# A change to a kernel

A Trainium2 kernel in raw Bass. Each change is traced through the code before it is run; then its result is given, and at the end why.

## The inputs

From the reference program:

~~~python
kernel_name = 'mk_lm_tower_d1_tok_ids768_r4_fb9ed2'
~~~

The reference program's inputs, by name, type and shape:

~~~text
x: int32 [32, 128]
mask_BS_i1_0: int32 [32, 128]
fside_BSS_graph: float32 [32, 128, 128]
L0_tok_tok_emb: float32 [30522, 192]
L0_tok_seg_emb: float32 [2, 192]
L0_tok_pos_emb: float32 [128, 192]
L0_tok_dense_w: float32 [192, 192]
L0_tok_dense_b: float32 [192]
L0_tok_ln_gamma: float32 [192]
L0_tok_ln_beta: float32 [192]
L0_attn_Wq: float32 [192, 768]
L0_attn_bq: float32 [768]
L0_attn_Wk: float32 [192, 768]
L0_attn_bk: float32 [768]
L0_attn_Wv: float32 [192, 768]
L0_attn_bv: float32 [768]
L0_attn_Wo: float32 [768, 192]
L0_attn_bo: float32 [192]
L0_ffn_Wr: float32 [8, 192]
L0_ffn_Wi: float32 [8, 768, 192]
L0_ffn_bi: float32 [8, 768]
L0_ffn_Wo: float32 [8, 192, 768]
L0_ffn_bo: float32 [8, 192]
~~~

## The kernel

This version passes the check below. Parts that the changes do not touch are left out, as marked.

~~~python
import concourse.bass as bass
from concourse import mybir
from contextlib import ExitStack
f32 = mybir.dt.float32
f32r = mybir.dt.float32r
bf16 = mybir.dt.bfloat16
i32 = mybir.dt.int32
u32 = mybir.dt.uint32
ALU = mybir.AluOpType
ACT = mybir.ActivationFunctionType
AX = mybir.AxisListType
P = 128
B, S, D = 32, 128, 192
DC = D // 2
NH, HD = 12, 64
A = NH * HD
HALF = 32
BAND = 2 * HALF + 1
G = 4
NG = B // G
SLOT = HALF + S
PITCH = NH * SLOT
HEAD_PAIRS = ((0, 4), (4, 6))
NE, F = 8, 768
# ... lines 25 to 40 stand in the diff
        value = eng.to_reg(value)
        eng.wait_ge(passed, 1)
    if not isinstance(value, int) or value > 0:
        eng.wait_ge(sem, value)
def exists(m):
    return not isinstance(m, int) or 0 <= m < B
def wait_count(eng, sem, value):
# ... lines 48 to 54 stand in the diff
    with ctx:
        def sb(name, shape, dt=f32):
            return ctx.enter_context(nc.sbuf_tensor(name, shape, dt))
        def sem(name):
            return ctx.enter_context(nc.semaphore(name))
        w_split = {m: qkv_split[:, i] for i, m in enumerate("qkv")}
        taken = [0]
        def part(a, b):
            at = taken[0]
# ... lines 64 to 68 left out
        seg0_pos = sb("seg0_pos", [P, D])
# ... lines 70 to 74 left out
        before = sb("before", [P, P], bf16)
        ones_bf = sb("ones_bf", [P, P], bf16)
        expert_i = sb("expert_i", [P, NE], i32)
        tile_i = sb("tile_i", [P, TILES], i32)
        step_i = sb("step_i", [P, STEPS], i32)
        token_i = sb("token_i", [P, B], i32)
        token_no = sb("token_no", [P, B])
        minus_half = sb("minus_half", [P, 1])
# ... lines 83 to 89 stand in the diff
        graph = [sb(f"graph{k}", [P, S]) for k in range(G)]
        seg_part = [sb(f"seg_part{k}", [P, D]) for k in range(2)]
        seg_pos = [sb(f"seg_pos{k}", [P, D]) for k in range(2)]
        emb = [sb(f"emb{k}", [P, D]) for k in range(2)]
        aggT = sb("aggT", [DC + 1, 2, S])
# ... lines 95 to 107 left out
        x_cat = [sb(f"x_cat{k}", [P, 4, P]) for k in range(2)]
        h_res = sb("h_res", [P, B, D])
        xT = sb("xT", [P, 4, G * S], f32r)
        qT, kT = part(A // P, G * S), part(A // P, G * S)
        score = [part(NH, S) for k in range(2)]
        up_raw = part(1, F)[:, 0, :]
        prob = [part(NH, S) for k in range(3)]
# ... lines 115 to 121 stand in the diff
        band_max0 = [sb(f"band_max0_{k}", [P, NH]) for k in range(2)]
        e_zero = [sb(f"e_zero{k}", [P, NH]) for k in range(2)]
# ... lines 124 to 129 left out
        h2 = [sb(f"h2_{k}", [P, D]) for k in range(2)]
        stats2 = sb("stats2", [P, 6])
        mv2 = sb("mv2", [P, 2])
        ve2 = sb("ve2", [P, 1])
        rstd2 = sb("rstd2", [P, 1])
        row_a = [sb(f"row_a{k}", [P, ROW]) for k in range(2)]
        row_b = [sb(f"row_b{k}", [P, ROW]) for k in range(2)]
# ... lines 137 to 145 left out
        e_gap = sb("e_gap", [P, 1])
        one_e = sb("one_e", [P, 1])
# ... lines 148 to 166 left out
        ps_probT = [ctx.enter_context(nc.psum_tensor(f"ps_probT{i}", [P, 512], f32)) for i in range(2)]
        ps_o = ctx.enter_context(nc.psum_tensor("ps_o", [P, 1024], f32))
        ps_a = ctx.enter_context(nc.psum_tensor("ps_a", [P, 512], f32))
        ps_x = ctx.enter_context(nc.psum_tensor("ps_x", [P, 512], f32))
# ... lines 171 to 178 left out
        ps_x2T = ps_agg
# ... lines 180 to 185 left out
        w_in = {m: sem(f"w{m}_in") for m in "qkv"}
        pad_zero = sem("pad_zero")
        setup_pool = sem("setup_pool")
# ... lines 189 to 199 stand in the diff
        wv_lo = sem("wv_lo")
# ... lines 201 to 203 left out
        seg_done = sem("seg_done")
        emb_done = sem("emb_done")
# ... lines 206 to 216 left out
        x_lo = sem("x_lo")
# ... lines 218 to 221 left out
        v_mm = [sem("v_mm_low"), sem("v_mm_high")]
        v_ev = [sem("v_ev_low"), sem("v_ev_high")]
        score_mm = sem("score_mm")
        score_ev = sem("score_ev")
        shear_out = sem("shear_out")
# ... lines 227 to 232 left out
        probT_mm = sem("probT_mm")
        probT_ev = sem("probT_ev")
        probT2_ev = sem("probT2_ev")
        oT_mm = sem("oT_mm")
        oT_ev = sem("oT_ev")
        rowb_x = sem("rowb_x")
# ... lines 239 to 248 left out
        placed = sem("placed")
        rank_free = sem("rank_free")
        row_done = sem("row_done")
# ... lines 252 to 272 left out
        def _(sp):
# ... lines 274 to 289 left out
            for m, raw in (("q", qT), ("k", kT), ("v", v)):
                w, flat = dram["w" + m], raw[:].rearrange("p a b -> p (a b)")
                sp.dma_start(flat[:, 0:A], w[0:P]).then_inc(w_in[m], 16)
                sp.dma_start(flat[0:64, A:2 * A], w[P:D]).then_inc(w_in[m], 16)
                sp.dma_start(flat[64:P, A:2 * A], w[0:64]).then_inc(w_in[m], 16)
                sp.dma_start(flat[:, 2 * A:3 * A], w[64:D]).then_inc(w_in[m], 16)
                for p in (64, 96):
                    sp.dma_start(bias_row[m][p:p + 1, :], dram["b" + m].rearrange("(o n) -> o n", o=1)).then_inc(w_in[m], 16)
            sp.dma_start(w_router[:], dram["router"].rearrange("(c p) e -> p c e", p=DC)).then_inc(const_in, 16)
            sp.dma_start(w_o[:], dram["wo"].rearrange("(c p) e -> p c e", p=P)).then_inc(const_in, 16)
            sp.wait_ge(setup_pool, CONSTANTS)
            sp.dma_start(shear[0:P * PITCH].rearrange("(n h m) -> n h m", h=NH, m=SLOT)[:, :, 0:HALF],
# ... lines 302 to 309 stand in the diff
                sp.dma_start(out[bass.ds(m * S, S), :], h2[k % 2][:]).then_inc(out_free[k % 2], 16)
            def shift(c, k):
                wait_apart(sp, setup_pool, score_ev, 2 * c + 2)
                sp.dma_start(shear[0:P * PITCH].rearrange("(n h m) -> n h m", h=NH, m=SLOT)[:, :, HALF:SLOT],
# ... lines 314 to 339 stand in the diff
            def load_up(e):
# ... lines 341 to 343 left out
                elif e == 2:
# ... lines 345 to 363 stand in the diff
                    for k in range(G):
                        wait_apart(sp, setup_pool, agg_mm, n + k + 1)
                        load_graph(n + 4 + k, k)
                for k in range(G):
# ... lines 368 to 375 left out
                        shift(c, k)
# ... lines 377 to 383 stand in the diff
            group(1)
            with sp.Fori(2, NG - 1) as g:
                group(g)
# ... lines 387 to 394 stand in the diff
        def _(pool):
            setup = [0]
            def made(ins):
                setup[0] += 1
                ins.then_inc(setup_pool, 1)
                pool.wait_ge(setup_pool, setup[0])
            made(pool.memset(ids[:, B:B + G], 0))
# ... lines 402 to 447 left out
            def stage_seg(g):
                wait_apart(pool, setup_pool, seg_done, 4 * g + 4)
                pool.tensor_copy(seg4[:], seg_f[:, bass.ds(4 * g + 4, G)]).then_inc(staged, 1)
                wait_apart(pool, setup_pool, staged, 2 * g + 4)
            def stage_ids(g):
                pool.tensor_copy(ids4[:], ids[:, bass.ds(4 * g + 8, G)]).then_inc(staged, 1)
                wait_apart(pool, setup_pool, staged, 2 * g + 5)
            def subtract_max(n, k):
                wait_apart(pool, setup_pool, max_done, 2 * n + 2)
                band = prob[k][:, :, 0:BAND]
# ... lines 458 to 472 stand in the diff
                                            row[k % 2][:], None).then_inc(free[k % 2], 16)
# ... lines 474 to 476 left out
            made(pool.memset(ident[:], 0.0))
            made(pool.affine_select(out=ident[:], in_=ident[:], compare_op=ALU.not_equal, fill=1.0, base=0,
                                    pattern=[[-1, P]], channel_multiplier=1))
            for k in range(2):
                made(pool.memset(x_cat[k][:, 3, :], 0.0))
                made(pool.memset(x_cat[k][:, 3, 64:65], 1.0))
                made(pool.memset(x_cat[k][:, 3, 96:97], 1.0))
            made(pool.iota(expert_i[:], pattern=[[1, NE]], base=0, channel_multiplier=0))
            made(pool.tensor_copy(expert_no[:], expert_i[:]))
            made(pool.iota(token_i[:], pattern=[[S, B]], base=0, channel_multiplier=1))
            made(pool.tensor_copy(token_no[:], token_i[:]))
            made(pool.tensor_scalar(route[:], expert_no[:], float(REGION), None, ALU.mult))
            made(pool.memset(ones_bf[:], 1.0))
            made(pool.memset(before[:], 1.0))
# ... lines 491 to 497 stand in the diff
                    embed(k, k)
# ... lines 499 to 512 left out
            for i, free in enumerate(rowa_free + rowb_free):
                pool.dma_start(rows[NOWHERE + i:NOWHERE + i + 1, 0:P], ident[0:1, :]).then_inc(free, 16)
            pool.iota(tile_i[:], pattern=[[1, TILES]], base=0, channel_multiplier=0).then_inc(later, 1)
            pool.iota(step_i[:], pattern=[[P, STEPS]], base=0, channel_multiplier=0).then_inc(later, 1)
            pool.memset(filler[:], 0.0).then_inc(later, 1)
            pool.wait_ge(later, 3)
# ... lines 519 to 525 stand in the diff
            pool.tensor_copy(ids4[:], ids[:, G:2 * G]).then_inc(staged, 1)
# ... lines 527 to 590 left out
        def _(act):
# ... lines 592 to 599 left out
            def x_t(a, k):
                act.wait_ge(xt_mm, a + 1)
                act.activation(xT[:, :, k * S:(k + 1) * S], ps_x[:].rearrange("p (c s) -> p c s", s=S),
                               ACT.Copy).then_inc(xt_ev, 1)
            def high(m, raw):
                act.wait_ge(w_in[m], 16 * 6)
                act.activation(w_split[m][:, 0:3, :].rearrange("p c n -> p (c n)"),
                               raw[:].rearrange("p a b -> p (a b)")[:, 0:3 * A], ACT.Copy).then_inc(w_hi, 1)
                act.wait_ge(setup_dve, 4)
                for p in (64, 96):
                    act.activation(w_split[m][p:p + 1, 4, :], bias_row[m][p:p + 1, :], ACT.Copy).then_inc(w_hi, 1)
# ... lines 611 to 632 left out
            def prob_t(n, k, u):
                act.wait_ge(probT_mm, 3 * n + u + 1)
                act.activation(probT[:, 4 * u:4 * u + 4, :], ps_probT[(3 * k + u) % 2][:].rearrange("p (h s) -> p h s", s=S),
                               ACT.Copy).then_inc(probT2_ev, 1)
            def fill(n, k):
                act.wait_ge(norm_done, 5 * n + 4)
# ... lines 639 to 649 stand in the diff
                act.activation(oT[:, c0:c1, :], ps_oT[:, c0:c1, :], ACT.Copy).then_inc(oT_ev, 1)
            def x2_t(n):
                act.wait_ge(x2T_mm, n + 1)
                act.activation(x2T[:], ps_x2T, ACT.Copy).then_inc(x2T_ev, 1)
            def exp_gap(n):
                act.wait_ge(choice, 8 * n + 8)
                act.activation(e_gap[:], gap[:], ACT.Exp).then_inc(e_gap_done, 1)
            act.wait_ge(setup_pool, EARLY)
# ... lines 658 to 733 left out
        def _(dve):
# ... lines 735 to 750 left out
            def x_parts(a, k):
# ... lines 752 to 754 left out
                cat = x_cat[k % 2][:].rearrange("p c s -> p (c s)")
# ... lines 756 to 791 left out
            def residual2(n, k):
# ... lines 793 to 795 left out
                dve.tensor_tensor(h2[k % 2][:], ps_attn, h_res[:, bass.ds(n, 1), :].rearrange("p o d -> p (o d)"),
                                  ALU.add).then_inc(h2_done, 1)
                dve.wait_ge(h2_done, 3 * n + 1)
                dve.bn_stats(stats2[:], h2[k % 2][:]).then_inc(h2_done, 1)
                wait_apart(dve, setup_pool, h2_done, 3 * n + 2)
                dve.bn_aggr(mv2[:], stats2[:]).then_inc(h2_done, 1)
# ... lines 802 to 808 stand in the diff
                dve.tensor_copy(logits[:], ps_logits).then_inc(choice, 1)
# ... lines 810 to 821 left out
            def place(n, k):
# ... lines 823 to 827 left out
                dve.tensor_tensor(pick1[:], where[:], is_1[:], ALU.mult).then_inc(placed, 1)
                dve.tensor_tensor(pick2[:], where[:], is_2[:], ALU.mult).then_inc(placed, 1)
                dve.wait_ge(placed, 9 * n + 3)
                dve.tensor_reduce(pos_f[:, 0:1], pick1[:], AX.X, ALU.add).then_inc(placed, 1)
                dve.tensor_reduce(pos_f[:, 1:2], pick2[:], AX.X, ALU.add).then_inc(placed, 1)
                dve.wait_ge(placed, 9 * n + 5)
                dve.wait_ge(rowb_free[k % 2], 8 * (n - k) + 16 * (k // 2) + 16)
                dve.tensor_copy(pos[k % 2][:], pos_f[:]).then_inc(placed, 1)
# ... lines 836 to 844 stand in the diff
            dve.memset(aggT[DC:DC + 1], 1.0).then_inc(setup_dve, 1)
# ... lines 846 to 945 left out
        def _(pe):
# ... lines 947 to 962 left out
            def turn_x(a, k, c=None):
                pe.wait_ge(x_lo, a + 1)
                wait_count(pe, xt_ev, a)
                if c is not None:
                    pe.wait_ge(v_ev[1], c + 1)
                    if exists(c - 4):
                        pe.wait_ge(choice, 8 * c - 31)
                for c in range(4):
                    mm = pe.transpose(ps_x[:, c * S:(c + 1) * S], x_cat[k % 2][:, c, :], ident[:])
                mm.then_inc(xt_mm, 1)
# ... lines 973 to 985 left out
            def values(n, k, half):
                for i, (cx, cw) in enumerate(TERMS):
                    mm = pe.matmul(ps_v[half][:, 0:A // 2], xT[:, cx, k * S:(k + 1) * S],
# ... lines 989 to 1001 left out
            def scores(g, k, u):
# ... lines 1003 to 1009 left out
                for i in range(i0, i1):
                    for o in range(2):
                        mm = pe.matmul(ps_score[:, o, i - i0, :], qT[64 * o:64 * o + 64, i, k * S:(k + 1) * S],
                                       kT[64 * o:64 * o + 64, i, k * S:(k + 1) * S], start=True, stop=True)
                mm.then_inc(score_mm, 1)
            def turn_prob(n, k, u):
# ... lines 1016 to 1023 left out
                for h in range(4 * u, 4 * u + 4):
                    mm = pe.transpose(ps_probT[i % 2][:, (h % 4) * S:(h % 4 + 1) * S], prob[k][:, h, :], ident[:])
                mm.then_inc(probT_mm, 1)
            def weigh(n, k, u):
                if u == 0:
                    pe.wait_ge(probT_ev, n + 1)
                else:
                    pe.wait_ge(probT2_ev, 2 * n + u)
                if u == 0:
                    pe.wait_ge(v_ev[0], n + 1)
                    pe.wait_ge(v_ev[1], n + 1)
                if u == 2:
                    wait_count(pe, h2_done, 3 * n - 2)
                for h in range(4 * u, 4 * u + 4):
                    r = 64 * (h % 2)
                    mm = pe.matmul(ps_oT[r:r + 64, h // 2, :], v[:, k, h * HD:(h + 1) * HD], probT[:, h, :],
                                   start=True, stop=True)
                if u:
                    mm.then_inc(oT_mm, 1)
            def output(n):
                pe.wait_ge(oT_ev, 2 * n + 2)
                for c in range(A // P):
                    mm = pe.matmul(ps_attn, oT[:, c, :], w_o[:, c, :], start=c == 0, stop=c == A // P - 1)
                mm.then_inc(attn_mm, 1)
            def turn_x2(n, k, mixed):
                pe.wait_ge(x2_done, n + 1)
                pe.wait_ge(h0_done, 3 * mixed - 2)
# ... lines 1051 to 1057 stand in the diff
                pe.wait_ge(xt_ev, turned)
# ... lines 1059 to 1061 left out
                for c in range(2):
                    mm = pe.matmul(ps_logits, x2T[:, c, :], w_router[:, c, :], start=c == 0, stop=c == 1)
                mm.then_inc(logit_mm, 1)
# ... lines 1065 to 1139 left out
            with pe.Fori(2, NG - 1) as g:
                group(g)
            group(NG - 1)
# ... lines 1143 to 1149 stand in the diff
        def sb(name, shape, dt=f32):
# ... lines 1151 to 1164 stand in the diff
        yw = [sb(f"yw{k}", [P, D]) for k in range(2)]
        token = [sb(f"token{k}", [P, 1], i32) for k in range(2)]
        ps_xT = ctx.enter_context(nc.psum_tensor("ps_xT", [P, 512], f32))
# ... lines 1168 to 1184 stand in the diff
        hT_ev = sem("hT_ev")
        y_mm = sem("y_mm")
# ... lines 1187 to 1363 stand in the diff
                    mm = pe.matmul(ps_y[:, k * 256:k * 256 + D], hT[:, c, :],
# ... lines 1365 to 1391 stand in the diff
            return ctx.enter_context(nc.sbuf_tensor(name, shape, dt))
        shared = [sb("route", [P, NE]), sb("ident", [P, P]), sb("tile_row", [P, TILES]), sb("step", [P, STEPS]),
                  sb("filler", [P, ROW]), sb("row_of", [P, TILES], i32), sb("expert_of", [P, TILES], i32),
                  sb("end_of", [P, NE], i32)]
# ... lines 1396 to 1402 stand in the diff
           L0_tok_dense_b, L0_tok_ln_gamma, L0_tok_ln_beta, L0_attn_Wq, L0_attn_bq, L0_attn_Wk, L0_attn_bk,
# ... lines 1404 to 1412 left out
    arrays = {
# ... lines 1414 to 1418 left out
        "attn_bo": as_is(L0_attn_bo), "router": turned(L0_ffn_Wr, 1, 0), "wi": turned(L0_ffn_Wi, 0, 2, 1),
        "bi": as_is(L0_ffn_bi), "wout": turned(L0_ffn_Wo, 0, 2, 1), "bo": as_is(L0_ffn_bo),
    }
    nc = bacc.Bacc("TRN2", target_bir_lowering=False, num_devices=1)
    dram = {n: nc.dram_tensor(f"in_{n}", a.shape, mb.dt.from_np(a.dtype), kind="ExternalInput").ap()
# ... lines 1424 to 1430 stand in the diff
    return r.results[0]["out_rows"].reshape(B, S, D)
~~~

## The check

Each version is built for the chip and then run in the instruction-level simulator with its race detector on. The run must end, and the outputs must be finite and agree with the reference within bounds. A version can fail by a data race, a semaphore race, a deadlock, NaN or inf, wrong values, a read of memory that it has not written, or a refusal by the build. The simulator fills memory that was never written with NaN and refuses most reads of bytes that still belong to an earlier tile. The race detector takes semaphore waits and drains, with what follows from them, as order. Queue order serves between TensorE's matmuls and transposes, except in the row-tile case below; on another engine it does not order a compute instruction's write after an earlier compute instruction's read, whatever the distance. It also counts as data races, when nothing orders them, two engines on one PSUM bank and 32-partition quadrant, reads included; two matmuls from different row tiles of one tiling mode into one bank and quadrant; and two Pool instructions in which different Q7 cores both read or both write the same 16 partitions, the cores being counted from each operand's start partition. A wait on an engine's compute instruction covers its earlier compute instructions. Most reads of SBUF or PSUM bytes last written under another tensor's name are refused, padding included.

## Change 1, to the kernel above

~~~diff
--- before.py
+++ after.py
@@ -25,16 +25,18 @@
 FC = F // P
 T = B * S
 REGION = T + P
-LOAD_AT = (30, 31, 32, 33, 34, 35)
-EARLY_EXPERTS = len(LOAD_AT)
+LOAD_AT = (30, 31, 32, 33, 33, 34, 34, 35)
 ROW = D + 2
 NOWHERE = NE * REGION
 TILES = (2 * T + NE * (P - 1)) // P
 NO_TOKEN = 2 * T
 STEPS = T // P
-EARLY, CONSTANTS = 6, 24
+EARLY, CONSTANTS = 6, 23
 KC = 5
-ROOM = (NE - 3) * KC * F
+KU = 4
+PARTS = 2 + 5
+ROOM = 25 * F
+UP_TERMS = ((0, 0, P), (1, 1, P), (2, 0, P), (0, 2, P), (3, 3, 66))
 TERMS = ((0, 0), (1, 1), (2, 2), (0, 3), (3, 4))
 def wait_apart(eng, passed, sem, value):
     if not isinstance(value, int):
@@ -48,7 +50,7 @@
     if not isinstance(value, int) or value > 0:
         eng.wait_ge(sem, value)
 def attention_block(nc, dram, shared):
-    route, ident, tile_row, step, filler, row_of, expert_of, end_of, w_in_all, qkv_split, room = shared
+    route, ident, tile_row, step, filler, row_of, expert_of, end_of, w_in_all, weights_in, qkv_split, room = shared
     x_ids, mask, graphT = dram["ids"], dram["mask"], dram["graphT"]
     out, shear, rows = dram["out"], dram["shear"], dram["rows"]
     ctx = ExitStack()
@@ -83,7 +85,7 @@
         ids = sb("ids", [P, B + G], i32)
         seg_i = sb("seg_i", [P, B + G], i32)
         seg_f = sb("seg_f", [P, B + G])
-        up_hi = sb("up_hi", [DC + 1, F], f32r)
+        up_hi = sb("up_hi", [P, F], f32r)
         ids4 = sb("ids4", [P, G], i32)
         seg4 = sb("seg4", [P, G])
         tok = [sb(f"tok{k}", [P, D]) for k in range(G)]
@@ -115,7 +117,6 @@
         v = part(G, A)
         prob.append(part(NH, S))
         assert taken[0] == ROOM
-        zeros = prob[3][:].rearrange("p (o h) s -> p o (h s)", o=2)[:, 0, :]
         bias_row = {m: s_[:].rearrange("p (o h) s -> p o (h s)", o=2)[:, o, :]
                     for m, s_, o in (("q", score[0], 0), ("k", score[0], 1), ("v", score[1], 0))}
         band_max = sb("band_max", [P, NH])
@@ -189,11 +190,9 @@
         setup_dve = sem("setup_dve")
         later = sem("later")
         plan = sem("plan")
-        zeros_out = sem("zeros_out")
         raw_in = sem("raw_in")
         raw_hi_done = sem("raw_hi_done")
         raw_lo_done = sem("raw_lo_done")
-        w_in_done = sem("w_in_done")
         split_out = sem("split_out")
         w_hi = sem("w_hi")
         w_lo = sem("w_lo")
@@ -302,8 +301,6 @@
                          prob[0][:, :, 0:HALF]).then_inc(pad_zero, 16)
             sp.dma_start(shear[P * PITCH:P * PITCH + HALF].rearrange("(o m) -> o m", o=1),
                          prob[0][0:1, 0, 0:HALF]).then_inc(pad_zero, 16)
-            sp.dma_start(dram["w_up"][:, 4, 64:P, :].rearrange("e p f -> p e f"),
-                         zeros[0:64].unsqueeze(1).broadcast_to([64, NE, F])).then_inc(zeros_out, 16)
             sp.wait_ge(pad_zero, 32)
             def store_h2(m, k):
                 wait_apart(sp, setup_pool, h2_done, 3 * m + 1)
@@ -314,26 +311,25 @@
                              score[k % 2][:]).then_inc(shear_out, 16)
                 wait_apart(sp, setup_pool, shear_out, 16 * c + 16)
                 wait_apart(sp, setup_pool, probT_mm, 3 * c - 9)
-                if isinstance(c, int) and c == 3:
-                    sp.wait_ge(zeros_out, 16)
                 sp.dma_start(prob[k][:, :, 0:BAND],
                              bass.AP(shear.tensor, 0, [[PITCH + 1, P], [SLOT, NH], [1, BAND]])).then_inc(band_in, 16)
             def load_raw(e, c):
-                value = 176 * e + 64 * c
+                value = 16 * PARTS * e + 32 * c
                 if not isinstance(value, int) or value > 0:
                     wait_apart(sp, setup_pool, split_out, value)
-                sp.dma_start(up_raw[0:DC], dram["wi"][bass.ds(e, 1), c * DC:(c + 1) * DC, :].rearrange("o p f -> (o p) f")
+                rows_ = (P, 64)[c]
+                sp.dma_start(up_raw[0:rows_], dram["wi"][bass.ds(e, 1), c * P:c * P + rows_, :].rearrange("o p f -> (o p) f")
                              ).then_inc(raw_in, 16)
                 if c:
-                    sp.dma_start(up_raw[DC:DC + 1], dram["bi"][bass.ds(e, 1), :]).then_inc(raw_in, 16)
+                    sp.dma_start(up_raw[64:65], dram["bi"][bass.ds(e, 1), :]).then_inc(raw_in, 16)
             def store_split(e, c):
                 wait_apart(sp, setup_pool, raw_lo_done, 2 * e + c + 1)
                 hi, lo = up_hi, up_raw
                 if c == 0:
-                    parts = ((hi, 0, 96, 0, 0), (hi, 0, 64, 1, 64), (hi, 64, 96, 2, 0), (lo, 0, 96, 3, 0))
+                    parts = ((hi, 0, P, 0, 0), (lo, 0, P, 2, 0))
                 else:
-                    parts = ((hi, 0, 32, 0, 96), (hi, 32, 96, 1, 0), (hi, 0, 96, 2, 32), (lo, 0, 32, 3, 96),
-                             (lo, 32, 96, 4, 0), (hi, 96, 97, 4, 64), (lo, 96, 97, 4, 96))
+                    parts = ((hi, 0, 64, 1, 0), (hi, 0, 64, 1, 64), (lo, 0, 64, 3, 0), (hi, 64, 65, 3, 64),
+                             (lo, 64, 65, 3, 65))
                 for src, r0, r1, chunk, at in parts:
                     sp.dma_start(dram["w_up"][bass.ds(e, 1), chunk, at:at + r1 - r0, :].rearrange("o p f -> (o p) f"),
                                  src[r0:r1].bitcast(f32)).then_inc(split_out, 16)
@@ -345,19 +341,22 @@
                     for m in range(2):
                         sp.wait_ge(v_mm[m], B)
                 elif e < 5:
+                    sp.wait_ge(v_mm[0], B)
+                    sp.wait_ge(v_mm[1], B)
+                    sp.wait_ge(score_mm, 2 * B)
+                elif e == 5:
                     sp.wait_ge(score_mm, 2 * B)
                     sp.wait_ge(shear_out, 16 * B)
-                elif e == 5:
-                    sp.wait_ge(split_out, 176 * NE)
-                    sp.wait_ge(probT_mm, 3 * (B - 3))
                 elif e == 6:
-                    sp.wait_ge(probT_mm, 3 * (B - 1))
-                    sp.wait_ge(oT_mm, 2 * (B - 3))
+                    sp.wait_ge(shear_out, 16 * B)
+                    sp.wait_ge(split_out, 16 * PARTS * NE)
                 else:
-                    sp.wait_ge(probT_mm, 3 * B)
-                    sp.wait_ge(oT_mm, 2 * B)
-                sp.dma_start(w_in_all[:, e].bitcast(f32), dram["w_up"][e].rearrange("c p f -> p c f")
-                             ).then_inc(w_in_done, 16)
+                    sp.wait_ge(probT_mm, 3 * (B - 2))
+                if e == 0:
+                    sp.wait_ge(split_out, 16 * PARTS * (NE - 2))
+                sp.dma_start(w_in_all[:, e, 0:3].bitcast(f32), dram["w_up"][e, 0:3].rearrange("c p f -> p c f")
+                             ).then_inc(weights_in[e], 16)
+                sp.dma_start(w_in_all[0:66, e, 3].bitcast(f32), dram["w_up"][e, 3, 0:66]).then_inc(weights_in[e], 16)
             def group(g):
                 n = 4 * g
                 if exists(n + 4):
@@ -377,7 +376,7 @@
                     if exists(c) and k % 2 == 0:
                         load_raw(g, k // 2)
                     if isinstance(g, int):
-                        for e in range(EARLY_EXPERTS):
+                        for e in range(NE):
                             if LOAD_AT[e] == c:
                                 load_up(e)
             group(0)
@@ -387,8 +386,7 @@
             group(NG - 1)
             group(NG)
             group(NG + 1)
-            sp.wait_ge(split_out, 176 * NE)
-            sp.wait_ge(w_in_done, 16 * EARLY_EXPERTS)
+            sp.wait_ge(split_out, 16 * PARTS * NE)
             for k in range(2):
                 sp.wait_ge(out_free[k], 16 * (B // 2 + 1))
         @block.gpsimd
@@ -458,15 +456,16 @@
                 pool.tensor_tensor(band, band, all_heads(band_max0[k % 2]), ALU.subtract).then_inc(sub_done, 1)
             def low_raw(e, c):
                 wait_apart(pool, setup_pool, raw_hi_done, 2 * e + c + 1)
-                pool.tensor_tensor(up_raw[0:DC + c].bitcast(f32r), up_raw[0:DC + c], up_hi[0:DC + c].bitcast(f32),
+                n = (P, 65)[c]
+                pool.tensor_tensor(up_raw[0:n].bitcast(f32r), up_raw[0:n], up_hi[0:n].bitcast(f32),
                                    ALU.subtract).then_inc(raw_lo_done, 1)
             def rstd2_(n):
                 rstd(h2_done, 3 * n + 3, mv2, ve2, rstd2, 1e-5, h2_rstd, n)
             def scatter(n, k):
                 wait_apart(pool, setup_pool, placed, 9 * n + 9)
-                pool.tensor_copy(row_a[k % 2][:, D + 1:D + 2], token_no[:, bass.ds(n, 1)]).then_inc(row_done, 1)
+                pool.tensor_copy(row_a[k % 2][:, 1:2], token_no[:, bass.ds(n, 1)]).then_inc(row_done, 1)
                 wait_apart(pool, setup_pool, rowb_x, n + 1)
-                pool.tensor_copy(row_b[k % 2][:, D + 1:D + 2], token_no[:, bass.ds(n, 1)]).then_inc(row_done, 1)
+                pool.tensor_copy(row_b[k % 2][:, 1:2], token_no[:, bass.ds(n, 1)]).then_inc(row_done, 1)
                 wait_apart(pool, setup_pool, row_done, 2 * n + 2)
                 for row, free, c in ((row_a, rowa_free, 0), (row_b, rowb_free, 1)):
                     pool.indirect_dma_start(rows, bass.IndirectOffsetOnAxis(ap=pos[k % 2][:, c:c + 1], axis=0),
@@ -491,7 +490,6 @@
             made(pool.affine_select(out=before[:], in_=before[:], compare_op=ALU.is_ge, fill=0.0, base=-1,
                                     pattern=[[1, P]], channel_multiplier=-1))
             made(pool.memset(prob[0][:, :, 0:HALF], 0.0))
-            made(pool.memset(zeros, 0.0))
             assert setup[0] == CONSTANTS
             for k in range(G + 2):
                 if 2 <= k < G:
@@ -519,7 +517,7 @@
             pool.tensor_copy(tile_no[:], tile_i[:]).then_inc(later, 1)
             pool.tensor_scalar(base[:], expert_no[:], float(REGION), None, ALU.mult).then_inc(later, 1)
             pool.tensor_copy(step[:], step_i[:]).then_inc(later, 1)
-            pool.memset(filler[:, D + 1:D + 2], float(NO_TOKEN)).then_inc(later, 1)
+            pool.memset(filler[:, 1:2], float(NO_TOKEN)).then_inc(later, 1)
             pool.wait_ge(later, 4)
             pool.tensor_scalar(tile_row[:], tile_no[:], float(P), None, ALU.mult).then_inc(later, 1)
             pool.wait_ge(emb_done, 2 * G)
@@ -639,11 +637,12 @@
                 act.activation(prob[k][:, :, BAND:S], all_heads(p_zero, S - BAND), ACT.Copy).then_inc(fill_done, 1)
             def high_raw(e, c):
                 act.wait_ge(raw_in, 48 * e + (16, 48)[c])
-                act.activation(up_hi[0:DC + c], up_raw[0:DC + c], ACT.Copy).then_inc(raw_hi_done, 1)
+                n = (P, 65)[c]
+                act.activation(up_hi[0:n], up_raw[0:n], ACT.Copy).then_inc(raw_hi_done, 1)
             def copy_row(n, k):
                 act.wait_ge(x2_done, n + 1)
                 act.wait_ge(rowb_free[k % 2], 8 * (n - k) + 16 * (k // 2) + 16)
-                act.activation(row_b[k % 2][:, 0:D], row_a[k % 2][:, 0:D], ACT.Copy).then_inc(rowb_x, 1)
+                act.activation(row_b[k % 2][:, 2:ROW], row_a[k % 2][:, 2:ROW], ACT.Copy).then_inc(rowb_x, 1)
             def o_t(n, half):
                 act.wait_ge(oT_mm, 2 * n + half + 1)
                 c0, c1 = ((0, 4), (4, 6))[half]
@@ -802,7 +801,7 @@
             def norm2(n, k):
                 dve.wait_ge(h2_rstd, 2 * n + 2)
                 dve.wait_ge(rowa_free[k % 2], 8 * (n - k) + 16 * (k // 2) + 16)
-                dve.tensor_scalar(row_a[k % 2][:, 0:D], h2[k % 2][:], mv2[:, 0:1], rstd2[:, 0:1],
+                dve.tensor_scalar(row_a[k % 2][:, 2:ROW], h2[k % 2][:], mv2[:, 0:1], rstd2[:, 0:1],
                                   ALU.subtract, ALU.mult).then_inc(x2_done, 1)
             def choose(n):
                 dve.wait_ge(logit_mm, n + 1)
@@ -836,9 +835,9 @@
                 dve.wait_ge(e_gap_done, n + 1)
                 dve.tensor_scalar(one_e[:], e_gap[:], 1.0, None, ALU.add).then_inc(placed, 1)
                 dve.wait_ge(placed, 9 * n + 7)
-                dve.reciprocal(row_a[k % 2][:, D:D + 1], one_e[:]).then_inc(placed, 1)
+                dve.reciprocal(row_a[k % 2][:, 0:1], one_e[:]).then_inc(placed, 1)
                 dve.wait_ge(placed, 9 * n + 8)
-                dve.tensor_tensor(row_b[k % 2][:, D:D + 1], row_a[k % 2][:, D:D + 1], e_gap[:], ALU.mult).then_inc(placed, 1)
+                dve.tensor_tensor(row_b[k % 2][:, 0:1], row_a[k % 2][:, 0:1], e_gap[:], ALU.mult).then_inc(placed, 1)
             dve.sem_inc(rank_free, 1)
             for s_ in out_free:
                 dve.sem_inc(s_, 16)
@@ -1051,7 +1050,7 @@
                 if exists(n + 4):
                     pe.wait_ge(v_ev[0], n + 5)
                 for c in range(2):
-                    mm = pe.transpose(ps_x2T[:, c, :], row_a[k % 2][:, c * DC:(c + 1) * DC], ident[:])
+                    mm = pe.transpose(ps_x2T[:, c, :], row_a[k % 2][:, 2 + c * DC:2 + (c + 1) * DC], ident[:])
                 mm.then_inc(x2T_mm, 1)
             def router(n, turned):
                 pe.wait_ge(x2T_ev, n + 1)
@@ -1143,7 +1142,7 @@
             group(NG)
             group(NG + 1)
 def expert_block(nc, dram, shared):
-    route, ident, tile_row, step, filler, row_of, expert_of, end_of, w_in_all = shared[:9]
+    route, ident, tile_row, step, filler, row_of, expert_of, end_of, w_in, weights_in = shared[:10]
     out, rows = dram["out"], dram["rows"]
     ctx = ExitStack()
     with ctx:
@@ -1151,14 +1150,13 @@
             return ctx.enter_context(nc.sbuf_tensor("ffn_" + name, shape, dt))
         def sem(name):
             return ctx.enter_context(nc.semaphore("ffn_" + name))
-        w_in = w_in_all
         w_out = sb("w_out", [P, NE, FC, D])
         out_b = sb("out_b", [P, NE, D])
         RING = 4
-        x = [sb(f"x{k}", [P, ROW]) for k in range(RING)]
-        tail = [sb(f"tail{k}", [P, ROW - D]) for k in range(RING)]
-        x_cat = [sb(f"x_cat{k}", [P, 4, P]) for k in range(2)]
-        xT = [sb(f"xT{k}", [P, 4, P], f32r) for k in range(2)]
+        AHEAD = 2
+        x = [sb(f"x{k}", [P, ROW + 64]) for k in range(RING)]
+        tail = [sb(f"tail{k}", [P, 2]) for k in range(RING)]
+        xT = [sb(f"xT{k}", [P, 4, P], f32r) for k in range(RING)]
         h = [sb(f"h{k}", [P, F]) for k in range(2)]
         hT = sb("hT", [P, FC, P])
         y = [sb(f"y{k}", [P, D]) for k in range(2)]
@@ -1168,17 +1166,17 @@
         ps_h = [ctx.enter_context(nc.psum_tensor(f"ps_h{k}", [P, 1024], f32)) for k in range(2)]
         ps_hT = ctx.enter_context(nc.psum_tensor("ps_hT", [P, 1024], f32))
         ps_y = ctx.enter_context(nc.psum_tensor("ps_y", [P, 512], f32))
-        weights_in = [sem(f"weights_in{e}") for e in range(NE)]
+        ps_xA = [ps_xT[:, 256 * k:256 * k + P] for k in range(2)]
+        ps_xB = [ps_xT[:, 256 * k + P:256 * k + 2 * P] for k in range(2)]
         w_ready = sem("w_ready")
         b_ready = sem("b_ready")
+        ones_made = sem("ones_made")
+        filled = sem("filled")
+        x_in = [sem(f"x_in{k}") for k in range(RING)]
+        tail_done = sem("tail_done")
+        xT_mm = sem("xT_mm")
         x_hi = sem("x_hi")
         x_lo = sem("x_lo")
-        started = sem("started")
-        made_d = sem("made_d")
-        filled = sem("filled")
-        x_in = [sem(f"x_in{k}") for k in range(RING)]
-        xT_mm = sem("xT_mm")
-        xT_ev = sem("xT_ev")
         h_mm = sem("h_mm")
         gelu_done = sem("gelu_done")
         hT_mm = sem("hT_mm")
@@ -1187,177 +1185,161 @@
         y_done = sem("y_done")
         added = sem("added")
         block = ctx.enter_context(nc.Block())
-        def load_out(e):
-            nc.sync.dma_start(w_out[:, e], dram["wout"][e].rearrange("(c p) n -> p c n", p=P)).then_inc(weights_in[e], 16)
-        def load_in(e):
-            nc.sync.dma_start(w_in[:, e].bitcast(f32), dram["w_up"][e].rearrange("c p f -> p c f")
-                              ).then_inc(weights_in[e], 16)
         def fill_rows(eng, experts):
             for e in experts:
                 at = eng.value_load(end_of[0:1, e:e + 1], min_val=0, max_val=NE * REGION - P)
                 eng.dma_start(rows[bass.ds(at, P), :], filler[:]).then_inc(filled, 16)
         @block.sync
         def _(sp):
-            sp.sem_inc(started, 1)
+            def load_out(e):
+                sp.dma_start(w_out[:, e], dram["wout"][e].rearrange("(c p) n -> p c n", p=P)).then_inc(weights_in[e], 16)
+            def ready(e):
+                sp.wait_ge(weights_in[e], 48)
+                sp.sem_inc(w_ready, 1)
+            def load_x(t):
+                k = t % RING
+                if t >= RING:
+                    sp.wait_ge(xT_mm, t - RING + 1)
+                    sp.wait_ge(tail_done, t - RING + 1)
+                at = sp.value_load(row_of[0:1, t:t + 1], min_val=0, max_val=NOWHERE)
+                sp.dma_start(x[k][:, 0:ROW], rows[bass.ds(at, P), :]).then_inc(x_in[k], 16)
+                sp.dma_start(x[k][:, ROW:ROW + 64], rows[bass.ds(at, P), ROW - 64:ROW]).then_inc(x_in[k], 16)
             fill_rows(sp, range(0, NE, 2))
             load_out(0)
             sp.wait_ge(filled, 16 * (NE + 1))
-            def ready(e):
-                sp.wait_ge(weights_in[e], 16 if e < EARLY_EXPERTS else 32)
-                sp.sem_inc(w_ready, 1)
-            def load(t, k):
-                at = sp.value_load(row_of[0:1, bass.ds(t, 1)], min_val=0, max_val=NOWHERE)
-                sp.dma_start(x[k][:], rows[bass.ds(at, P), :]).then_inc(x_in[k], 16)
-            for k in range(RING):
-                load(k, k)
+            for t in range(RING):
+                load_x(t)
             load_out(1)
             sp.dma_start(out_b[:], bass.AP(dram["bo"].tensor, 0, [[0, P], [D, NE], [1, D]])).then_inc(b_ready, 16)
+            for e in range(2, NE):
+                load_out(e)
             ready(0)
-            for t in range(3):
-                sp.wait_ge(x_lo, 2 * t + 2)
-                load(t + RING, t)
-                load_out(t + 2)
-            for e in range(5, NE):
-                load_out(e)
-            for e in range(EARLY_EXPERTS, NE):
-                load_in(e)
+            for t in range(RING, RING + 2):
+                load_x(t)
             for e in range(1, NE):
                 ready(e)
-            sp.wait_ge(x_lo, 2 * 3 + 2)
-            load(3 + RING, 3)
-            with sp.Fori(1, TILES // RING - 1) as r:
-                for k in range(RING):
-                    t = RING * r + k
-                    wait_apart(sp, started, x_lo, 2 * t + 2)
-                    load(t + RING, k)
-            for t in range(TILES // RING * RING, TILES):
-                sp.wait_ge(x_lo, 2 * (t - RING) + 2)
-                load(t, t % RING)
+            for t in range(RING + 2, TILES):
+                load_x(t)
         @block.gpsimd
         def _(pool):
-            def add(t, k):
-                wait_apart(pool, started, y_done, 3 * t + 3)
+            def add(t):
+                k = t % 2
+                pool.wait_ge(y_done, 3 * t + 3)
                 pool.indirect_dma_start(out, bass.IndirectOffsetOnAxis(ap=token[k][:], axis=0), yw[k][:], None,
                                         bounds_check=T - 1, oob_is_err=False, compute_op=ALU.add).then_inc(added, 16)
-                wait_apart(pool, started, added, 16 * t + 16)
-            with pool.Fori(0, TILES // 2) as r:
-                for k in range(2):
-                    add(2 * r + k, k)
-            add(TILES - 1, (TILES - 1) % 2)
+                pool.wait_ge(added, 16 * t + 16)
+            for t in range(TILES):
+                add(t)
         @block.scalar
         def _(act):
             fill_rows(act, range(1, NE, 2))
             act.dma_start(rows[NOWHERE:NOWHERE + P, :], filler[:]).then_inc(filled, 16)
-            def split(t, k, kx):
-                act.wait_ge(x_in[kx], 16 * (t // RING) + 16 if isinstance(t, int) else 4 * (t - kx) + 16)
-                wait_count(act, xT_mm, t - 1)
-                cat = x_cat[k][:].rearrange("p c s -> p (c s)")
-                act.activation(cat[:, 0:D].bitcast(f32r), x[kx][:, 0:D], ACT.Copy).then_inc(x_hi, 1)
-                act.activation(cat[:, 2 * D:2 * D + 64].bitcast(f32r), x[kx][:, P:D], ACT.Copy).then_inc(x_hi, 1)
-            def x_t(t, k):
+            def high(t):
+                k, b = t % RING, t % 2
                 act.wait_ge(xT_mm, t + 1)
-                act.activation(xT[k][:], ps_xT[:].rearrange("p (c s) -> p c s", s=P), ACT.Copy).then_inc(xT_ev, 1)
-            def gelu(t, k):
+                if t >= RING:
+                    act.wait_ge(h_mm, t - RING + 1)
+                act.activation(xT[k][:, 0:2, :], ps_xT[:, 256 * b:256 * b + 256].rearrange("p (c s) -> p c s", s=P),
+                               ACT.Copy).then_inc(x_hi, 1)
+                act.activation(xT[k][0:64, 3, :], ps_xB[b][0:64], ACT.Copy).then_inc(x_hi, 1)
+            def gelu(t):
                 act.wait_ge(h_mm, t + 1)
-                act.activation(h[k][:], ps_h[k][:, 0:F], ACT.Gelu).then_inc(gelu_done, 1)
-            act.wait_ge(made_d, 4)
-            split(0, 0, 0)
-            split(1, 1, 1)
-            x_t(0, 0)
-            x_t(1, 1)
-            split(2, 0, 2)
-            gelu(0, 0)
-            def turn(t, k, kx):
-                gelu(t, k)
-                x_t(t + 1, 1 - k)
-                split(t + 2, k, kx)
-            with act.Fori(0, (TILES - 3) // 4) as r:
-                for k in range(4):
-                    turn(4 * r + 1 + k, (k + 1) % 2, (k + 3) % 4)
-            for t in range((TILES - 3) // 4 * 4 + 1, TILES - 2):
-                turn(t, t % 2, (t + 2) % 4)
-            gelu(TILES - 2, (TILES - 2) % 2)
-            x_t(TILES - 1, (TILES - 1) % 2)
-            gelu(TILES - 1, (TILES - 1) % 2)
+                if t >= 2:
+                    act.wait_ge(hT_mm, 2 * t - 2)
+                act.activation(h[t % 2][:], ps_h[t % 2][:, 0:F], ACT.Gelu).then_inc(gelu_done, 1)
+            for t in range(AHEAD):
+                high(t)
+            for t in range(TILES):
+                if t + AHEAD < TILES:
+                    high(t + AHEAD)
+                gelu(t)
         @block.vector
         def _(dve):
-            for k in range(2):
-                dve.memset(x_cat[k][:, 3, 64:P], 0.0).then_inc(made_d, 1)
-                dve.wait_ge(made_d, 2 * k + 1)
-                dve.memset(x_cat[k][:, 3, 64:P:32], 1.0).then_inc(made_d, 1)
-            def low(t, k, kx):
+            for k in range(RING):
+                dve.memset(xT[k][64:66, 3, :].bitcast(f32), 1.0).then_inc(ones_made, 1)
+            def keep_tail(t):
+                k = t % RING
+                dve.wait_ge(x_in[k], 32 * (t // RING) + 32)
+                if t >= RING:
+                    dve.wait_ge(y_done, 3 * (t - RING) + 3)
+                dve.tensor_copy(tail[k][:], x[k][:, 0:2]).then_inc(tail_done, 1)
+            def low(t):
+                k, b = t % RING, t % 2
                 dve.wait_ge(x_hi, 2 * t + 2)
-                cat = x_cat[k][:].rearrange("p c s -> p (c s)")
-                dve.tensor_tensor(cat[:, D:2 * D], x[kx][:, 0:D], cat[:, 0:D], ALU.subtract).then_inc(x_lo, 1)
-                if not isinstance(t, int) or t >= RING:
-                    dve.wait_ge(y_done, 3 * t + 3 - 3 * RING)
-                dve.tensor_copy(tail[kx][:], x[kx][:, D:ROW]).then_inc(x_lo, 1)
+                dve.tensor_tensor(xT[k][:, 2, :], ps_xA[b], xT[k][:, 0, :].bitcast(f32), ALU.subtract).then_inc(x_lo, 1)
+                dve.tensor_tensor(xT[k][64:P, 1, :], ps_xB[b][64:P], xT[k][64:P, 1, :].bitcast(f32),
+                                  ALU.subtract).then_inc(x_lo, 1)
             def h_t(t):
-                for half in range(2):
+                for half, (c0, c1) in enumerate(((0, 4), (4, 6))):
                     dve.wait_ge(hT_mm, 2 * t + half + 1)
-                    c0, c1 = ((0, 4), (4, 6))[half]
+                    if t:
+                        dve.wait_ge(y_mm, t)
                     dve.tensor_copy(hT[:, c0:c1, :], ps_hT[:, c0 * P:c1 * P].rearrange("p (c s) -> p c s", s=P)).then_inc(hT_ev, 1)
-            def add_bias(t, k):
-                e = dve.value_load(expert_of[0:1, bass.ds(t, 1)], min_val=0, max_val=NE - 1)
+            def add_bias(t):
+                k = t % 2
+                e = dve.value_load(expert_of[0:1, t:t + 1], min_val=0, max_val=NE - 1)
                 dve.wait_ge(y_mm, t + 1)
                 dve.tensor_tensor(y[k][:], ps_y[:, k * 256:k * 256 + D],
                                   out_b[:, bass.ds(e, 1), :].rearrange("p o n -> p (o n)"), ALU.add).then_inc(y_done, 1)
-            def weigh(t, k, kx):
+            def weigh(t):
+                k, kx = t % 2, t % RING
                 dve.wait_ge(y_done, 3 * t + 1)
-                if not isinstance(t, int) or t >= 2:
-                    dve.wait_ge(added, 16 * t - 16)
+                if t >= 2:
+                    dve.wait_ge(added, 16 * (t - 2) + 16)
                 dve.tensor_scalar(yw[k][:], y[k][:], tail[kx][:, 0:1], None, ALU.mult).then_inc(y_done, 1)
                 dve.tensor_copy(token[k][:], tail[kx][:, 1:2]).then_inc(y_done, 1)
-            def turn(t, k):
-                low(t + 2, k % 2, (k + 2) % 4)
-                add_bias(t - 1, (k - 1) % 2)
+            for t in range(AHEAD):
+                keep_tail(t)
+                low(t)
+            dve.wait_ge(b_ready, 16)
+            for t in range(TILES):
+                if t + AHEAD < TILES:
+                    keep_tail(t + AHEAD)
+                if t:
+                    add_bias(t - 1)
+                if t + AHEAD < TILES:
+                    low(t + AHEAD)
                 h_t(t)
-                weigh(t - 1, (k - 1) % 2, (k - 1) % 4)
-            low(0, 0, 0)
-            low(1, 1, 1)
-            dve.wait_ge(b_ready, 16)
-            low(2, 0, 2)
-            h_t(0)
-            for t in range(1, 4):
-                turn(t, t % 4)
-            with dve.Fori(1, (TILES - 2) // 4) as r:
-                for k in range(4):
-                    turn(4 * r + k, k)
-            for t in range((TILES - 2) // 4 * 4, TILES - 2):
-                turn(t, t % 4)
-            for t in range(TILES - 2, TILES):
-                add_bias(t - 1, (t - 1) % 2)
-                h_t(t)
-                weigh(t - 1, (t - 1) % 2, (t - 1) % 4)
-            add_bias(TILES - 1, (TILES - 1) % 2)
-            weigh(TILES - 1, (TILES - 1) % 2, (TILES - 1) % 4)
+                if t:
+                    weigh(t - 1)
+            add_bias(TILES - 1)
+            weigh(TILES - 1)
         @block.tensor
         def _(pe):
-            def turn_x(t, k):
-                pe.wait_ge(x_lo, 2 * t + 1)
-                wait_count(pe, xT_ev, t)
-                for c in range(4):
-                    mm = pe.transpose(ps_xT[:, c * P:(c + 1) * P], x_cat[k][:, c, :], ident[:])
-                mm.then_inc(xT_mm, 1)
+            def turn_x(t):
+                k, b = t % RING, t % 2
+                pe.wait_ge(x_in[k], 32 * (t // RING) + 32)
+                if t >= 2:
+                    pe.wait_ge(x_lo, 2 * (t - 2) + 2)
+                pe.transpose(ps_xA[b], x[k][:, 2:2 + P], ident[:])
+                pe.transpose(ps_xB[b], x[k][:, 2 + P:2 + 2 * P], ident[:]).then_inc(xT_mm, 1)
             def expert(t):
-                return pe.value_load(expert_of[0:1, bass.ds(t, 1)], min_val=0, max_val=NE - 1)
-            def up(t, k, e):
+                return pe.value_load(expert_of[0:1, t:t + 1], min_val=0, max_val=NE - 1)
+            def up(t, e):
+                k = t % RING
                 pe.wait_ge(w_ready, e + 1)
-                pe.wait_ge(xT_ev, t + 1)
+                pe.wait_ge(x_lo, 2 * t + 2)
+                if t >= 2:
+                    pe.wait_ge(gelu_done, t - 1)
                 for c0, c1 in ((0, 512), (512, F)):
-                    for i, (cx, cw) in enumerate(TERMS):
-                        mm = pe.matmul(ps_h[k][:, c0:c1], xT[k][:, cx, :],
-                                       w_in[:, bass.ds(e, 1), cw, c0:c1].rearrange("p o f -> p (o f)"),
-                                       start=i == 0, stop=i == KC - 1)
+                    for i, (cx, cw, n) in enumerate(UP_TERMS):
+                        mm = pe.matmul(ps_h[t % 2][:, c0:c1], xT[k][0:n, cx, :],
+                                       w_in[0:n, bass.ds(e, 1), cw, c0:c1].rearrange("p o f -> p (o f)"),
+                                       start=i == 0, stop=i == len(UP_TERMS) - 1)
                 mm.then_inc(h_mm, 1)
-            def turn_h(t, k):
+            def turn_h(t):
                 for half, (c0, c1) in enumerate(((0, 4), (4, 6))):
                     if half == 0:
                         pe.wait_ge(gelu_done, t + 1)
+                    if t:
+                        pe.wait_ge(hT_ev, 2 * t - 1 + half)
                     for c in range(c0, c1):
-                        mm = pe.transpose(ps_hT[:, c * P:(c + 1) * P], h[k][:, c * P:(c + 1) * P], ident[:])
+                        mm = pe.transpose(ps_hT[:, c * P:(c + 1) * P], h[t % 2][:, c * P:(c + 1) * P], ident[:])
                     mm.then_inc(hT_mm, 1)
-            def down(t, k, e):
+            def down(t, e):
+                k = t % 2
+                if t >= 2:
+                    pe.wait_ge(y_done, 3 * (t - 2) + 1)
                 for c in range(FC):
                     if c in (0, 4):
                         pe.wait_ge(hT_ev, 2 * t + (1 if c == 0 else 2))
@@ -1365,27 +1347,20 @@
                                    w_out[:, bass.ds(e, 1), c, :].rearrange("p o n -> p (o n)"),
                                    start=c == 0, stop=c == FC - 1)
                 mm.then_inc(y_mm, 1)
-            turn_x(0, 0)
-            turn_x(1, 1)
-            up(0, 0, expert(0))
-            def turn(t, k):
-                turn_h(t - 1, k)
-                up(t, (k + 1) % 2, expert(t))
-                e = expert(t - 1)
-                turn_x(t + 1, k)
-                down(t - 1, k, e)
-            for t in (1, 2, 3, 4):
-                turn(t, (t - 1) % 2)
-            with pe.Fori(0, (TILES - 3 - 4) // 4) as r:
-                for k in range(4):
-                    turn(4 * r + 5 + k, k % 2)
-            for t in range(5 + (TILES - 3 - 4) // 4 * 4, TILES - 1):
-                turn(t, (t - 1) % 2)
-            turn_h(TILES - 2, (TILES - 2) % 2)
-            up(TILES - 1, (TILES - 1) % 2, expert(TILES - 1))
-            down(TILES - 2, (TILES - 2) % 2, expert(TILES - 2))
-            turn_h(TILES - 1, (TILES - 1) % 2)
-            down(TILES - 1, (TILES - 1) % 2, expert(TILES - 1))
+            pe.wait_ge(ones_made, RING)
+            for t in range(AHEAD):
+                turn_x(t)
+            for t in range(TILES):
+                if t:
+                    turn_h(t - 1)
+                up(t, expert(t))
+                e = expert(t - 1) if t else None
+                if t + AHEAD < TILES:
+                    turn_x(t + AHEAD)
+                if t:
+                    down(t - 1, e)
+            turn_h(TILES - 1)
+            down(TILES - 1, expert(TILES - 1))
 def tower(nc, dram):
     with ExitStack() as ctx:
         def sb(name, shape, dt=f32):
@@ -1396,7 +1371,8 @@
         with ExitStack() as first_user:
             qkv_split = first_user.enter_context(nc.sbuf_tensor("qkv_split", [P, 3, KC, A], f32r))
             room = first_user.enter_context(nc.sbuf_tensor("room", [P, ROOM], f32))
-        shared += [sb("w_in_all", [P, NE, KC, F], f32r), qkv_split, room]
+        weights_in = [ctx.enter_context(nc.semaphore(f"weights_in{e}")) for e in range(NE)]
+        shared += [sb("w_in_all", [P, NE, KU, F], f32r), weights_in, qkv_split, room]
         attention_block(nc, dram, shared)
         expert_block(nc, dram, shared)
 def kernel(x, mask_BS_i1_0, fside_BSS_graph, L0_tok_tok_emb, L0_tok_seg_emb, L0_tok_pos_emb, L0_tok_dense_w,
@@ -1424,7 +1400,7 @@
             for n, a in arrays.items()}
     dram["out"] = nc.dram_tensor("out_rows", (T, D), f32, kind="ExternalOutput").ap()
     dram["shear"] = nc.dram_tensor("shear", (P * PITCH + HALF,), f32, kind="Internal").ap()
-    dram["w_up"] = nc.dram_tensor("w_up", (NE, KC, P, F), f32, kind="Internal").ap()
+    dram["w_up"] = nc.dram_tensor("w_up", (NE, KU, P, F), f32, kind="Internal").ap()
     dram["rows"] = nc.dram_tensor("rows", (NOWHERE + P, ROW), f32, kind="Internal").ap()
     tower(nc, dram)
     r = run_bass_kernel_spmd(nc, [{f"in_{n}": a for n, a in arrays.items()}], core_ids=[0])
~~~

### Trace

1. Hunks in the diff's order.
- Constants: eight entries in `LOAD_AT`, `CONSTANTS` 23, `KU = 4`, `PARTS = 7`, `ROOM = 25 * F`, `UP_TERMS`.
- Attention: `up_hi` goes to 128 rows; `zeros`, `zeros_out` and `w_in_done` go; `load_raw`, `store_split`, `high_raw` and `low_raw` use 128/65 rows; `load_up` has new waits and signals `weights_in[e]`.
- Rows: weight and token move to columns 0 and 1, data to 2:194.
- Expert block: `x` is 258 wide, `x_cat` goes, the raw rows are transposed into halves of `ps_xT`, the hi/lo split follows the transpose, and all loops are unrolled.
- Tower: `w_in_all` shrinks from `KC` to `KU` chunks; `weights_in` is created there.
- DRAM: `w_up` shrinks to `KU` chunks.

2. Counts. The removed `made(pool.memset(zeros, 0.0))` is one `made`, so 24 becomes 23. `store_split` sends 2 then 5 DMAs, 112 per expert; `load_raw(e, 1)` waits 112e + 32 and `load_raw(e, 0)` waits 112e. `raw_in` gets 16 + 32 = 48 per expert, as `high_raw` expects. Each `weights_in[e]` gets 16 + 16 from `load_up` and 16 from `load_out`, which meets `wait_ge(weights_in[e], 48)`. These close.

3. Is the arithmetic complete? `x` holds data at 2:194 and data 128:192 again at 194:258. `ps_xA` is data 0:128; `ps_xB` is data 128:192 twice. xT chunk 0 is hi, chunk 1 is hi over lo, chunk 2 is lo, chunk 3 is hi in rows 0:64 and ones in rows 64:66. w chunk 0 is hi 0:128, chunk 1 is hi 128:192 twice, chunk 2 is lo 0:128, chunk 3 is lo 128:192 and the bias hi and lo. The five terms give hi*hi, lo*hi, hi*lo and the bias. Chunk 3 of `w_in` is read only in 0:66, which `load_up` fills. Values close.

4. Does the early weight load overwrite live room bytes? One expert is 4*768*4 = 12288 B. `qkv_split` is 46080 B. Room offsets: qT 0, kT 12288, scores 24576, up_raw 36864, prob0 39936, prob1 46080, prob2 52224, v 58368, prob3 70656, end 76800. Expert 3 crosses from the V weights into qT and waits for `v_mm` and `score_mm`. Experts 4 and 5 cover qT, kT and part of score 0. Expert 6 covers the other scores and up_raw and waits for `shear_out` and all of `split_out`. Expert 7 covers prob0 and prob1, last turned for n = 28 and 29; 3 * (B - 2) = 90 covers both. This closes for `w_in_all` itself.

5. What lies above `w_in_all`? It is 8*4*768*4 = 98304 B, while the freed pair was 46080 + 76800 = 122880 B. Formerly 8*5*768*4 = 122880 matched exactly. `first_user` closes before `sb("w_in_all", ...)`, so the final 24576 B (prob2, v and prob3) are free while `attention_block` still uses them through `room`. With the stack reuse that the aliasing relies on, the attention block's first tensors start at 98304. Printed among them are `seg0_pos`, `before`, `ones_bf`, `up_hi`, `tok`, `graph` and `emb`. Loads of the raw V weights into `v` would then meet loads into some of the attention block's first tensors with no order between them. The exact victim depends on left-out allocations and on the allocator. The Trainium skill's DMA page says that two DMAs through the same engine are not ordered, so sharing the SP queue would not repair overlapping writes. A read under the other name would also be refused, but an overlapping write comes first.

6. Is `ps_xT` safe? `[P, 512]` f32 is 2048 B per partition: one bank. `ps_xA` and `ps_xB` for both b lie inside it, at columns 0, 128, 256 and 384. The Trainium skill's PSUM page states that two engines may not touch one bank and quadrant at once, even at disjoint columns, and that semaphores must guard by bank.

7. First trips. PE runs `turn_x(0)`, then `turn_x(1)`. The latter waits only for `x_in[1]` at 32, since `if t >= 2` skips `x_lo`. ACT `high(0)` waits `xT_mm` at 1 and reads columns 0:256. Does any increment order `high(0)` against the writes of `turn_x(1)` at 256:512? `high(0)` does not wait for `xT_mm` 2, and PE does not wait for `x_hi`. Nothing orders them. The bank and all four quadrants coincide, so this is a conflict as the checker counts it.

8. Middle trip, t = 10. PE `turn_x(12)` waits `x_lo` 22, which is `low(10)`. DVE `low(11)` comes in DVE trip 9, after `add_bias(8)` and before `h_t(9)`. PE before `turn_x(12)` has run `turn_h(9)`, which waits for evictions of tile 8, and `up(10)`. Neither waits for `low(11)`. So PE may write columns 0:256 while DVE reads 256:512. ACT `high(12)` beside DVE `low(11)` has the same gap. The last trips, such as `turn_x(70)`, repeat it. The old code used one full-bank group and waited `xT_ev` before each turn.

9. Other banks. `ps_hT` halves lie in separate banks at 0:512 and 512:768. `ps_y` halves share a bank, but `down(t)` waits `hT_ev` of tile t, which DVE issues after `add_bias(t-1)`, so that one closes. `xT[k]` reuse waits `h_mm` t - 3 in `high(t)`; `x[k]` reuse waits `xT_mm` and `tail_done`. For `tail`, `keep_tail` waits `y_done` of t - 4. These close.

10. Hang check. PE `up(0)` needs `w_ready` 1, which SP raises after the weight loads without waiting on PE, since only four x tiles precede it. `ready(1..7)` needs DMAs alone after `load_x(4)` and `load_x(5)`. Those need `xT_mm` 2 and `tail_done` 2, both reached at the start. No cycle shows in the expert block.

11. Weighing. The `ps_xT` bank conflict rests wholly on printed lines and is unordered on every schedule. The 24576 B overlap in the attention block would be met earlier and also begins as unordered writes, although it might surface as a refused read. Both point mainly to a data race, which is the forecast.

Verdict before the run: it fails with a data race (chance of passing: 4 in 100).

### Result

The version failed with a data race.

~~~text
RaceCondition: Single-core race (core 0)
WRITE(room) without proper synchronization with prior op READ(seg0_pos) which is Pool instruction #18, but this WRITE is only synchronized with Pool instructions through #4. The current op is SDMA packets on HWDGE queue of SP (qSPDynamicHW) engines 0,1,2,3,4,5,6,7,8,9,10,11,12,13,14,15 (#26 on engine 0).
Prior Instruction I-582 :  PL TensorTensor wait:S[seg_done]>=1 out=[dt.float32@seg_pos0_set:[[192, 128], [1, 192]]] in=[dt.float32@seg_part0_set:[[192, 128], [1, 192]], dt.float32@seg0_pos_set:[[192, 128], [1, 192]]] op=AluOpType.add  update:S[emb_done]++1
Current Instruction I-78 :  SP DMACopy out=[dt.float32@room_set+14592:[[19200, 128], [1, 768]]] in=[dt.float32@in_wv_set:[[768, 128], [1, 768]]] queue=qSPDynamicHW mode=Copy oob_is_err=True cce_op=AluOpType.bypass single_packet=False ant_dge_precooked=True  update:S[wv_in]+=16
~~~

## Trying a fix

Step 5 found it. The current write's room offset 14592 is 58368 B, v's start; behind qkv_split it is 104448, past w_in_all's 98304, so it meets Pool #18's read of seg0_pos. A held tail supplies the missing 24576 B. Steps 7 and 8's ps_xT gap is mended too.

~~~diff
--- before.py
+++ after.py
@@ -1310,6 +1310,6 @@
                 k, b = t % RING, t % 2
                 pe.wait_ge(x_in[k], 32 * (t // RING) + 32)
-                if t >= 2:
-                    pe.wait_ge(x_lo, 2 * (t - 2) + 2)
+                if t:
+                    pe.wait_ge(x_lo, 2 * t)
                 pe.transpose(ps_xA[b], x[k][:, 2:2 + P], ident[:])
                 pe.transpose(ps_xB[b], x[k][:, 2 + P:2 + 2 * P], ident[:]).then_inc(xT_mm, 1)
@@ -1374,4 +1374,5 @@
         weights_in = [ctx.enter_context(nc.semaphore(f"weights_in{e}")) for e in range(NE)]
         shared += [sb("w_in_all", [P, NE, KU, F], f32r), weights_in, qkv_split, room]
+        sb("room_end", [P, 3 * KC * A + ROOM - NE * KU * F])
         attention_block(nc, dram, shared)
         expert_block(nc, dram, shared)
~~~

The tail is 11520 + 19200 - 24576 = 6144 floats, restoring the old 122880 B; the printed expert tensors grow only by about 1 KiB. Each turn_x now waits for both low halves of the previous tile, which follow its high copies, so one engine at a time holds ps_xT. low(t + 1) precedes turn_x(t + 2) without a cycle. Left-out allocations, register use and the float32r memset remain risks. Chance of passing: 77 in 100.

The patched version passed the check.

The run confirms the two hunks together; neither was tested alone, so the `ps_xT` wait is not proven necessary by a run, and the patched version was not run on a chip. The overlap is cured, not silenced. Given up are the overlap of `turn_x(t)` with `low(t - 1)` and the 24576 B saving, since the tower holds `room_end` through the expert block too. Opening it in `attention_block`, before that block's other tensors, should free it sooner; that placement was not run.

## Why change 1 failed

The rule for the first fault comes from the message: a write must be ordered after an earlier read of the same bytes. With `KC` 5, `w_in_all` took 8*5*768*4 = 122880 B and covered the closed pair exactly; that fit, not a wait, protected these lines.

The rule for the second is in the check: two engines on one PSUM bank and quadrant race unless ordered. The old wait for `xT_ev` before each turn protected it.

A chip could be harmed too (not run), since two live tensors share real SBUF bytes, and V weights landing before the Pool read corrupt `seg0_pos`.

The trace in hindsight. The forecast was right. Step 5 decided it; it rested on stack reuse and left-out allocations, and the message settles both. Step 11 says "begins as unordered writes"; the reported pair is a Pool read, then a DMA write. Steps 7 and 8 named a second fault, the `ps_xT` bank shared by `turn_x(1)` and `high(0)`. Its counts hold, but no run shows it, as the overlap stopped the first run and the patched version already has `pe.wait_ge(x_lo, 2 * t)`, which makes each turn wait for the previous tile's `low`.

To carry over. When a tensor is laid over the bytes of closed tensors that are still in use, and its shape shrinks, recompute its total against theirs; any shortfall goes to the next allocation.
